# A change to a kernel

A Trainium2 kernel in raw Bass. Each change is traced through the code before it is run; then its result is given, and at the end why.

## The inputs

From the reference program:

~~~python
kernel_name = 'mk_vit_tower_d1_tok_img1024_r4_b16b6e'
~~~

The reference program's inputs, by name, type and shape:

~~~text
x: float32 [32, 3, 224, 224]
L0_tok_W: float32 [256, 588]
L0_tok_b: float32 [256]
L0_attn_wq: float32 [256, 256]
L0_attn_wk: float32 [256, 64]
L0_attn_wv: float32 [256, 64]
L0_attn_wo: float32 [256, 256]
L0_ffn_clip_x: float32 [1]
L0_ffn_clip_down: float32 [1]
L0_ffn_w_gate: float32 [704, 256]
L0_ffn_w_up: float32 [704, 256]
L0_ffn_w_down: float32 [256, 704]
~~~

## The kernel

This version passes the check below. Parts that the changes do not touch are left out, as marked.

~~~python
from contextlib import ExitStack
import numpy as np
import concourse.bass as bass
from concourse import mybir
F32 = mybir.dt.float32
BF16 = mybir.dt.bfloat16
FP16 = mybir.dt.float16
INT8 = mybir.dt.int8
ALU = mybir.AluOpType
ACT = mybir.ActivationFunctionType
AX = mybir.AxisListType
P = 128
IMAGES, CHANNELS, PATCH, GRID = 32, 3, 14, 16
TOKENS = GRID * GRID
TB = TOKENS // P
D = 256
DC = D // P
K_PATCH = CHANNELS * PATCH * PATCH
KC = -(-(K_PATCH + 1) // P)
K_LAST = K_PATCH + 1 - (KC - 1) * P
HEADS, KV, HD = 16, 4, 16
GROUPS = HEADS // KV
QK = HEADS + KV
QKV_COLS = (HEADS + 2 * KV) * HD
I = 704
IM = -(-I // P)
IH = I - (IM - 1) * P
EPS = 1e-5
QMAX = 127.0
PARTS = ((0, 0), (0, 1), (1, 0))
ROUND = 1.5 * 2.0 ** 23
MASKED = -1e30
FAR = 60000.0
W_UNIT = 64.0
M_UNIT = 64.0
SCALE = HD ** -0.5
PAIRS_U = 6
PAIRS_S = HEADS // 2
UNIT_TILES = [(0, 0), (1, 0), (1, 1)]
GT = 512
NG = IMAGES * TOKENS // GT
GTT = GT // P
A_HALVES = ((0, 3 * GT), (3 * GT, (IM - 1) * GT + GT // 2))
A_COLS = (IM - 1) * GT + GT // 2
POOL_M = (1, 4)
DVE_M = (0, 2, 3, 5)
class Image:
    def __init__(self, pair, offset):
        self.pair, self.offset = pair, offset
        self.known = isinstance(pair, int)
        self.n = 2 * pair + offset
        self.parity = offset % 2
        self.half = pair + offset // 2
    def __add__(self, k):
        return Image(self.pair, self.offset + k)
    def exists(self):
        return not self.known or 0 <= self.n < IMAGES
FIRST_LOOPED, LOOPED_PAIRS = 4, (IMAGES - 8) // 2
LEAD_IN = [Image(0, n) for n in range(-2, FIRST_LOOPED)]
LEAD_OUT = [Image(0, n) for n in range(FIRST_LOOPED + 2 * LOOPED_PAIRS, IMAGES + 1)]
def over_images(eng, step):
    for x in LEAD_IN:
        step(x)
    with eng.Fori(0, LOOPED_PAIRS) as i:
        step(Image(i, FIRST_LOOPED))
        step(Image(i, FIRST_LOOPED + 1))
    for x in LEAD_OUT:
        step(x)
def wait(eng, sem, value):
    if isinstance(value, int) and value <= 0:
        return
    eng.wait_ge(sem, value)
JOBS = [("patch", 0), ("o_t", 0), ("o_t", 1), ("qkv", 0), ("qkv", 1), ("out", 0)]
PLACE = {"patch": 2, "qkv": 2, "o_t": -1, "out": -1}
PER_IMAGE = {"patch": 1, "qkv": 2, "o_t": 2, "out": 1}
def vit_layer(nc, x_t, w_emb, w_qkv, w_o, w_gate, w_up, w_down, clips, rope, eye, tri, out):
    with ExitStack() as ctx:
        def sem(name):
            return ctx.enter_context(nc.semaphore(name))
        def sb(name, shape, dt):
            return ctx.enter_context(nc.sbuf_tensor(name, shape, dt))
        act_all = sb("act_all", [P, NG * A_COLS], F32)
        wg_t = sb("wg_t", [P, DC, I], BF16)[:, :, :]
        wu_t = sb("wu_t", [P, DC, I], BF16)[:, :, :]
        wd_t = sb("wd_t", [P, IM, D], BF16)
        w_scale = sb("w_scale", [P, 2 * IM + DC], F32)
        down_row = sb("down_row", [P, D], F32)
        peak = sb("peak", [P, 32], F32)
        small = sb("small", [P, 18], F32)
        round_bias = small[:, 17:18]
        gate_scale = sb("gate_scale", [P, 2 * IM], F32)
        eye_k = sb("eye_k", [P, P], F32)
        eye_b = sb("eye_b", [P, P], BF16)
        ffn = sb("ffn", [P, 5120], F32)
        H_AT = NG * A_COLS - IMAGES * TB * D
        h_all = act_all[:, H_AT:NG * A_COLS]
        at = [0]
        def part(cols, dt=F32, rows=P):
            words = cols if dt == F32 else cols // 2
            view = act_all[0:rows, at[0]:at[0] + words]
            at[0] += words
            assert at[0] <= H_AT
            return view if dt == F32 else view.bitcast(dt)
        xt = [part(KC * TOKENS).rearrange("p (c t) -> p c t", c=KC) for _ in range(2)]
        x_parts = [part(2 * KC * TOKENS, FP16).rearrange("p (s c t) -> p s c t", s=2, c=KC) for _ in range(2)]
        we = part(2 * KC * D, FP16).rearrange("p (s c e) -> p s c e", s=2, c=KC)
        wqkv = part(2 * DC * QKV_COLS, FP16).rearrange("p (s c e) -> p s c e", s=2, c=DC)
        wo = part(2 * DC * D, FP16).rearrange("p (s c e) -> p s c e", s=2, c=DC)
        raw = act_all[:, NG * A_COLS - KC * D - DC * QKV_COLS - DC * D:NG * A_COLS]
        raw_we = raw[:, 0:KC * D].rearrange("p (c e) -> p c e", c=KC)
        raw_wqkv = raw[:, KC * D:KC * D + DC * QKV_COLS].rearrange("p (c e) -> p c e", c=DC)
        raw_wo = raw[:, KC * D + DC * QKV_COLS:KC * D + DC * QKV_COLS + DC * D].rearrange("p (c e) -> p c e", c=DC)
        h_parts = part(2 * TB * D, FP16).rearrange("p (s e) -> p s e", s=2)
        h_t = part(2 * DC * TOKENS, FP16).rearrange("p (s b c t) -> p s b c t", s=2, b=TB, c=DC)
        qkv = part(TB * QKV_COLS).rearrange("p (b e) -> p b e", b=TB)
        rot_a = part(TB * QK * HD).rearrange("p (b h d) -> p b h d", b=TB, h=QK)
        rot_b = part(TB * QK * HD).rearrange("p (b h d) -> p b h d", b=TB, h=QK)
        qk = part(TB * QK * HD).rearrange("p (b h d) -> p b h d", b=TB, h=QK)
        qk_of_qkv = qkv[:, :, 0:QK * HD].rearrange("p b (h d) -> p b h d", h=QK)
        rope_s = part(2 * TB * HD).rearrange("p (s b h d) -> p s b h d", s=2, b=TB, h=1)
        stacks = [part(TB * QK * 64, FP16).rearrange("p (b h k) -> p b h k", b=TB, h=QK) for _ in range(2)]
# ... lines 122 to 128 left out
        on = part(TB * D).rearrange("p (b e) -> p b e", b=TB)
# ... lines 130 to 152 left out
        down_n = part(DC * I).rearrange("p (c i) -> p c i", c=DC)
        down_q = part(DC * I, BF16).rearrange("p (c i) -> p c i", c=DC)
        w_inv = part(2 * IM + DC)
        down_diag = part(DC * P).rearrange("p (c h) -> p c h", c=DC)
        ones = part(P)
        x8 = [ffn[:, 256 * k:256 * (k + 1)].bitcast(INT8) for k in range(2)]
        xq = [ffn[:, 512 + 512 * k:1024 + 512 * k].bitcast(BF16).rearrange("p (t e) -> p t e", t=GTT)
              for k in range(2)]
        xq_t = [ffn[:, 1536 + 512 * k:2048 + 512 * k].bitcast(BF16).rearrange("p (b c t) -> p b c t", b=GTT, c=DC)
                for k in range(2)]
        silu = [ffn[:, 2560 + 512 * k:3072 + 512 * k] for k in range(3)]
        up_sb = [ffn[:, 4096 + 512 * k:4608 + 512 * k] for k in range(2)]
        h_in = [ffn[:, 1024 * k:1024 * (k + 1)].rearrange("p (t e) -> p t e", t=GTT) for k in range(4)]
        scaled = ffn[:, 4096:5120]
        q8 = [w.rearrange("p c i -> p (c i)").bitcast(INT8) for w in (wg_t, wu_t)]
        aq = [act_all[:, A_COLS // 2 * k:A_COLS // 2 * (k + 1)].bitcast(BF16) for k in range(2)]
        pair = [ctx.enter_context(nc.psum_tensor(f"pair{k}", [P, 1024], F32)) for k in range(4)]
        bank = [pair[k // 2][:, 512 * (k % 2):512 * (k % 2 + 1)] for k in range(8)]
        shared = bank[0:2]
        st_bank = bank[2:4]
        max_bank = bank[4:6]
        o_bank = bank[6:8]
        emb_loaded = sem("emb_loaded")
        consts_loaded = sem("consts_loaded")
        ffn_loaded = sem("ffn_loaded")
        waits_passed = sem("waits_passed")
        consts_ready = sem("consts_ready")
        prep = sem("prep")
        weights_quantised = sem("weights_quantised")
        weights_turned = sem("weights_turned")
        weights_ready = sem("weights_ready")
        xt_loaded = [sem("xt_loaded0"), sem("xt_loaded1")]
        weights_high = sem("weights_high")
        weights_split = sem("weights_split")
        x_high_ready = sem("x_high_ready")
        x_low_ready = sem("x_low_ready")
        on_high_ready = sem("on_high_ready")
        done = {k: sem(f"{k}_done") for k in PLACE}
        read = {k: sem(f"{k}_read") for k in PLACE}
        max_turned = [sem("max_turned0"), sem("max_turned1")]
        first_turned = [sem("first_turned0"), sem("first_turned1")]
        second_turned = [sem("second_turned0"), sem("second_turned1")]
        on_low_ready = sem("on_low_ready")
        on_turned = [sem("on_turned0"), sem("on_turned1")]
        stats_done = sem("stats_done")
        var_ready = sem("var_ready")
        rstd_ready = sem("rstd_ready")
        h_high_ready = sem("h_high_ready")
        h_low_ready = sem("h_low_ready")
        h_turned = [sem("h_turned0"), sem("h_turned1")]
        centre_done = sem("centre_done")
        centred = sem("centred")
        v_ready = sem("v_ready")
        rot_a_ready = sem("rot_a_ready")
        rot_b_ready = sem("rot_b_ready")
        qk_ready = sem("qk_ready")
        high_ready = sem("high_ready")
        low_ready = sem("low_ready")
        stack_copied = sem("stack_copied")
        unit_scored = sem("unit_scored")
        unit_reduced = sem("unit_reduced")
        max_merged = sem("max_merged")
        max_ready = sem("max_ready")
        scored = sem("scored")
        exp_done = sem("exp_done")
        masked = sem("masked")
        pv_done = sem("pv_done")
        o_copied = sem("o_copied")
        sums_ready = sem("sums_ready")
        h1_stored = [sem("h1_stored0"), sem("h1_stored1")]
        stats2_done = sem("stats2_done")
        var2_ready = sem("var2_ready")
        rstd2_ready = sem("rstd2_ready")
        xn2_ready = sem("xn2_ready")
        peak_ready = sem("peak_ready")
        scales = sem("scales")
# ... lines 229 to 252 left out
        CONSTS, FFN_WEIGHTS = 16 * 6, 16 * 7
        out_rows = out.rearrange("b (t p) e -> p b t e", p=P)
        out_grp = out.rearrange("(g a) (t p) e -> p g (a t) e", p=P, a=2)
        def fence(eng):
            eng.sem_inc(waits_passed, 1)
        def h_of(img, tb=None):
            if tb is None:
                return h_all[:, bass.ds(img.n * (TB * D), TB * D)]
            return h_all[:, bass.ds(img.n * (TB * D) + tb * D, D)]
        block = ctx.enter_context(nc.Block())
        @block.sync
        def _(sp):
            def load_x(par, n):
                sp.dma_start(xt[par], x_t[n]).then_inc(xt_loaded[par], 16)
# ... lines 267 to 282 left out
            def store_h1(n, k):
                sp.wait_ge(read["out"], n + 1)
                sp.dma_start(out_rows[:, bass.ds(n, 1)] if not isinstance(n, int) else out_rows[:, n:n + 1],
                             h1[k].rearrange("p (a t) e -> p a t e", a=1)).then_inc(h1_stored[k], 16)
            sp.dma_start(down_n, w_down.rearrange("(c p) i -> p c i", p=P)).then_inc(ffn_loaded, 16)
            def next_x(n):
                sp.wait_ge(x_high_ready, n - 1)
                sp.wait_ge(x_low_ready, n - 1)
                load_x(n % 2, n)
            def turn_h(n):
                sp.wait_ge(h_low_ready, n + 1)
                if n > 0:
                    sp.wait_ge(done["qkv"], n * 2)
                sp.dma_start_transpose(h_t.rearrange("p s b c t -> p (s b c) t"),
                                       h_parts.rearrange("p s e -> p (s e)")).then_inc(h_turned[n % 2], 16)
            def turn_max(n):
                sp.wait_ge(high_ready, n + 1)
                if n > 0:
                    sp.wait_ge(unit_scored, n * PAIRS_U)
                sp.dma_start_transpose(max_op.rearrange("p b g t -> p (b g) t"),
                                       max_stack.rearrange("p b h k -> p (b h k)")).then_inc(max_turned[n % 2], 16)
            def turn_stack(n):
                sp.wait_ge(stack_copied, n + 1)
                sp.wait_ge(low_ready, n + 1)
                sp.wait_ge(max_ready, n + 1)
                if n >= 2:
                    sp.wait_ge(scored, (n - 1) * PAIRS_S)
                for first, last, turned in ((4, 10, first_turned), (0, 4, second_turned)):
                    for tb in range(TB):
                        sp.dma_start_transpose(
                            qk_op[n % 2][:, first:last, tb * P:(tb + 1) * P],
                            stacks[n % 2][:, tb, 2 * first:2 * last, :].rearrange("p h k -> p (h k)")
                        ).then_inc(turned[n % 2], 16)
            def turn_on(n):
                sp.wait_ge(on_low_ready, n + 1)
                if n > 0:
                    sp.wait_ge(done["out"], n)
                sp.dma_start_transpose(on_t.rearrange("p s b c t -> p (s b c) t"),
                                       on_parts.rearrange("p s e -> p (s e)")).then_inc(on_turned[n % 2], 16)
            def step(x):
                v, z, y, w = (x + 5).exists(), (x + 2).exists(), (x + 1).exists(), (x + -1).exists()
                if z:
                    turn_h(x.n + 2)
                if w:
                    turn_on(x.n - 1)
                if v:
                    next_x(x.n + 5)
                if w:
                    store_h1(x.n - 1, (x.n - 1) % 2)
                if y:
                    turn_stack(x.n + 1)
                if z:
                    turn_max(x.n + 2)
            next_x(2)
            for n in range(-2, IMAGES + 1):
                step(Image(0, n))
            for k in range(2):
                sp.wait_ge(h1_stored[k], 8 * IMAGES)
            def turn_x(g, k):
                if g == 0:
                    sp.wait_ge(xq_first_ready, 1)
                else:
                    sp.wait_ge(xq_ready, g)
                if g >= 2:
                    sp.wait_ge(up_done, (g - 1) * IM)
                sp.dma_start_transpose(xq_t[k].rearrange("p b c t -> p (b c) t"),
                                       xq[k].rearrange("p t e -> p (t e)")).then_inc(xq_turned[k], 16)
            for g in range(NG):
                turn_x(g, g % 2)
            for k in range(2):
                sp.wait_ge(xq_turned[k], 8 * NG)
            sp.wait_ge(act_ready, len(DVE_M) * NG)
            sp.wait_ge(act_by_pool, len(POOL_M) * NG)
            def load_g(g, slot):
                sp.dma_start(h_in[slot], out_grp[:, g]).then_inc(g_loaded[slot], 16)
            def store_g(turn, slot, load=True):
                g = 4 * turn + slot
                sp.wait_ge(y_ready, g + 1)
                sp.dma_start(out_grp[:, g], h_in[slot]).then_inc(y_stored[slot], 16)
                if load:
                    other = (slot + 2) % 4
                    sp.wait_ge(y_stored[other], 16 * (turn if slot < 2 else turn + 1))
                    load_g(g + 2, other)
            for g in range(4):
                load_g(g, g)
            for g in range(4):
                store_g(0, g, load=(g >= 2))
            with sp.Fori(1, NG // 4 - 1) as i:
                for slot in range(4):
                    store_g(i, slot)
            for slot in range(4):
                store_g(NG // 4 - 1, slot, load=(slot < 2))
            for slot in range(4):
                sp.wait_ge(y_stored[slot], 16 * (NG // 4))
        @block.tensor
        def _(pe):
            def take_bank(img, job):
                at = JOBS.index(job)
                x, back = img + -PLACE[job[0]], 2
                while back < 4 * len(JOBS):
                    turn, place = divmod(at - back, len(JOBS))
                    kind, nth = JOBS[place]
                    last = x + (PLACE[kind] + turn)
                    if last.exists():
                        wait(pe, read[kind], last.n * PER_IMAGE[kind] + (nth + 1))
                        break
                    back += 2
                return shared[at % 2]
            def patch(x, tb):
                z = x + 2
                b = shared[JOBS.index(("patch", 0)) % 2][:, tb * D:(tb + 1) * D]
                if tb == 0:
                    take_bank(z, ("patch", 0))
                if x.known and z.n == 0 and tb == 0:
                    pe.wait_ge(weights_split, 1)
                if tb == 0:
                    pe.wait_ge(x_high_ready, z.n + 1)
                    pe.wait_ge(x_low_ready, z.n + 1)
                xs = x_parts[z.parity]
                for c in range(KC):
                    k = P if c < KC - 1 else K_LAST
                    for sx, sw in PARTS:
                        mm = pe.matmul(b, xs[0:k, sx, c, tb * P:(tb + 1) * P], we[0:k, sw, c, :],
                                       start=(c == 0 and (sx, sw) == PARTS[0]),
                                       stop=(c == KC - 1 and (sx, sw) == PARTS[-1]))
                if tb == TB - 1:
                    mm.then_inc(done["patch"], 1)
            def project(x, tb):
                z = x + 2
                b = take_bank(z, ("qkv", tb))
                pe.wait_ge(h_turned[z.parity], z.half * 16 + 16)
                if x.known and z.n == 0 and tb == 0:
                    pe.wait_ge(weights_split, 3)
                for c in range(DC):
                    for sx, sw in PARTS:
                        mm = pe.matmul(b[:, 0:QKV_COLS], h_t[:, sx, tb, c, :], wqkv[:, sw, c, :],
                                       start=(c == 0 and (sx, sw) == PARTS[0]),
                                       stop=(c == DC - 1 and (sx, sw) == PARTS[-1]))
                mm.then_inc(done["qkv"], 1)
            def unit_pair(x, p):
                y = x + 1
                qt, kt = UNIT_TILES[p // 2]
                if x.known and y.n == 0 and p == 0:
                    pe.wait_ge(weights_ready, 2)
                if p == 0:
# ... lines 428 to 474 left out
            def o_turn(x, tb):
                w = x + -1
                b = take_bank(w, ("o_t", tb))
                if tb == 0:
                    pe.wait_ge(o_copied, w.n * 2 + 2)
                for g in range(GROUPS):
                    mm = pe.transpose(b[:, g * P:(g + 1) * P], o_sb[:, g, tb * P:(tb + 1) * P], eye_f)
                mm.then_inc(done["o_t"], 1)
            def out_project(x):
                w = x + -1
                b = take_bank(w, ("out", 0))
                pe.wait_ge(on_turned[w.parity], w.half * 16 + 16)
                for tb in range(TB):
                    for c in range(DC):
                        for sx, sw in PARTS:
                            mm = pe.matmul(b[:, tb * D:(tb + 1) * D], on_t[:, sx, tb, c, :],
                                           wo[:, sw, c, :], start=(c == 0 and (sx, sw) == PARTS[0]),
                                           stop=(c == DC - 1 and (sx, sw) == PARTS[-1]))
                mm.then_inc(done["out"], 1)
            def turn_weights(k):
                pe.wait_ge(weights_quantised, k + 1)
# ... lines 496 to 518 left out
            def centre_weights():
                pe.wait_ge(consts_ready, 1)
                for c in range(DC):
                    mm = pe.matmul(bank[2][:, 0:QKV_COLS], ones, raw_wqkv[:, c, :], start=(c == 0),
                                   stop=(c == DC - 1))
                mm.then_inc(centre_done, 1)
            centre_weights()
            def step(x):
                z, y, w = (x + 2).exists(), (x + 1).exists(), (x + -1).exists()
                X = x.exists()
                if z:
                    patch(x, 0)
                if w:
                    attend(x + -1, 1)
                if z:
                    patch(x, 1)
                if X:
                    score_pair(x, 0)
                if y:
                    unit_pair(x, 0)
                if X:
                    score_pair(x, 1)
                if w:
                    o_turn(x, 0)
                if w:
                    o_turn(x, 1)
                if X:
                    score_pair(x, 2)
                if y:
                    unit_pair(x, 1)
                if X:
                    score_pair(x, 3)
                if y:
                    unit_pair(x, 2)
                if z:
                    project(x, 0)
                if X:
                    score_pair(x, 4)
                if y:
                    unit_pair(x, 3)
                if z:
                    project(x, 1)
                if X:
                    attend(x, 0)
                    score_pair(x, 5)
                if y:
                    unit_pair(x, 4)
                if X:
                    score_pair(x, 6)
                if w:
                    out_project(x)
                if y:
                    unit_pair(x, 5)
                if X:
                    score_pair(x, 7)
                if x.known and x.n == -2:
                    turn_weights(0)
                    turn_weights(1)
                    turn_weights(2)
            over_images(pe, step)
            def spread_peak(col):
                pe.matmul(bank[1][:, 0:P], small[:, col:col + 1].to_broadcast([P, P]), eye_k[:, :],
                          start=True, stop=True, skip_group_check=True).then_inc(peak_spread, 1)
# ... lines 582 to 617 left out
            spread_peak(8)
            def down(g, k):
                if not isinstance(g, int) or g >= 2:
                    pe.wait_ge(down_scaled, g - 1)
                for m in range(IM):
                    if m % 3 == 0:
                        pe.wait_ge(aq_ready, g * 2 + (m // 3 + 1))
                    for t in range(GTT):
                        b = bank[2 * k + t // 2][:, (t % 2) * D:(t % 2 + 1) * D]
                        if m < IM - 1:
                            o = m * GT + t * P
                            lhs, rhs = aq[k][:, o:o + P], wd_t[:, m, :]
                        else:
                            rows, o = slice(IH * (t // 2), IH * (t // 2) + IH), m * GT + (t % 2) * P
                            lhs, rhs = aq[k][rows, o:o + P], wd_t[rows, m, :]
                        mm = pe.matmul(b, lhs, rhs, start=(m == 0 and t % 2 == 0), stop=(m == IM - 1),
                                       skip_group_check=True)
                mm.then_inc(down_done, 1)
            down(0, 0)
            down(1, 1)
            with pe.Fori(1, NG // 2) as i:
                down(2 * i, 0)
                down(2 * i + 1, 1)
        @block.scalar
        def _(act):
            def embedded(x):
                z = x + 2
                act.wait_ge(done["patch"], z.n + 1)
                fence(act)
                act.activation(h_of(z), shared[JOBS.index(("patch", 0)) % 2][:, :],
                               ACT.Copy, scale=1.0 / W_UNIT).then_inc(read["patch"], 1)
                wait(act, h_turned[z.parity - 1], (z + -1).half * 16 + 16)
                act.wait_ge(read["patch"], z.n + 1)
                fence(act)
                act.activation(h_parts[:, 0], h_of(z), ACT.Copy).then_inc(h_high_ready, 1)
            def x_high(x):
                v = x + 3
                act.wait_ge(xt_loaded[v.parity], v.half * 16 + 16)
                wait(act, done["patch"], v.n - 1)
                act.activation(x_parts[v.parity][:, 0], xt[v.parity], ACT.Copy).then_inc(x_high_ready, 1)
            def projected(x, tb):
                z = x + 2
                act.wait_ge(done["qkv"], z.n * 2 + (tb + 1))
                if tb == 0:
                    act.wait_ge(rstd_ready, z.n + 1)
                    wait(act, rot_a_ready, z.n)
                    wait(act, rot_b_ready, z.n)
                    wait(act, v_ready, z.n)
                act.activation(qkv[:, tb, :], shared[JOBS.index(("qkv", tb)) % 2][:, 0:QKV_COLS],
                               ACT.Copy, scale=rstd[:, tb:tb + 1]).then_inc(read["qkv"], 1)
            def values(x):
                y = x + 1
                act.wait_ge(read["qkv"], y.n * 2 + 2)
                wait(act, pv_done, y.n * 2 - 2)
                act.activation(v_aug[y.parity][:, :, :, 0:HD],
                               qkv[:, :, QK * HD:QKV_COLS].rearrange("p b (h d) -> p b h d", h=KV),
                               ACT.Copy).then_inc(v_ready, 1)
            def high(x):
                z = x + 2
                act.wait_ge(qk_ready, z.n + 1)
                wait(act, max_turned[z.parity - 1], (z + -1).half * 16 + 16)
                wait(act, stack_copied, z.n)
                wait(act, low_ready, z.n)
                act.activation(max_stack[:, :, :, 0:16], qk[:, :, :, :], ACT.Copy).then_inc(high_ready, 1)
            def exp_pair(x, i):
                act.wait_ge(scored, x.n * PAIRS_S + (i + 1))
                if i % 4 == 0:
                    wait(act, pv_done, x.n * 2 + (i // 4 - 1))
                o = 2 * (i % 4)
                act.activation(probs[i // 4][:, o:o + 2, 0:3, :].rearrange("p h k s -> p h (k s)"),
                               pair[1][:, :].rearrange("p (h c) -> p h c", h=2)[:, :, 0:3 * P],
                               ACT.Exp, scale=SCALE).then_inc(exp_done, 1)
            def o_copy(img, b):
                act.wait_ge(pv_done, img.n * 2 + (b + 1))
                if b == 0:
                    wait(act, done["o_t"], img.n * 2)
                act.activation(o_sb[:, 2 - 2 * b:4 - 2 * b, :].rearrange("p g t -> p (g t)"), o_bank[b][:, :],
                               ACT.Copy).then_inc(o_copied, 1)
            def on_high(x):
                w = x + -1
                act.wait_ge(read["o_t"], w.n * 2 + 2)
                wait(act, on_turned[w.parity - 1], (w + -1).half * 16 + 16)
                act.activation(on_parts[:, 0], on.rearrange("p b e -> p (b e)"), ACT.Copy).then_inc(on_high_ready, 1)
            def weights_turned_copy():
                for k, t in enumerate((wg_t, wu_t)):
                    act.wait_ge(weights_turned, k + 1)
                    for c in range(DC):
                        op = act.activation(t[:, c, :], bank[2 + 2 * k + c][:, 0:I // 2].bitcast(BF16), ACT.Copy)
                op.then_inc(weights_ready, 1)
# ... lines 707 to 716 left out
            def step(x):
                v, z, y, w = (x + 3).exists(), (x + 2).exists(), (x + 1).exists(), (x + -1).exists()
                X = x.exists()
                if w:
                    o_copy(x + -1, 1)
                if z:
                    embedded(x)
                if X:
                    exp_pair(x, 0)
                    exp_pair(x, 1)
                if y:
                    values(x)
                if X:
                    exp_pair(x, 2)
                if v:
                    x_high(x)
                if X:
                    exp_pair(x, 3)
                if w:
                    on_high(x)
                if X:
                    exp_pair(x, 4)
                if z:
                    projected(x, 0)
                    projected(x, 1)
                if X:
                    exp_pair(x, 5)
                    o_copy(x, 0)
                    exp_pair(x, 6)
                    exp_pair(x, 7)
                if z:
                    high(x)
                if x.known and x.n == -2:
                    weights_turned_copy()
            over_images(act, step)
            act.activation(small[:, 14:15], small[:, 0:1], ACT.Silu)
            def widen_first():
                act.wait_ge(x_first_quantised, 1)
                act.activation(xq[0].rearrange("p t e -> p (t e)"), x8[0], ACT.Copy).then_inc(xq_first_ready, 1)
            def copy_up(g, m):
                j = POOL_M.index(m)
                act.wait_ge(up_done, g * IM + (m + 1))
                wait(act, act_by_pool, g * len(POOL_M) + (j - 1))
                act.activation(up_sb[j], bank[5 + m % 3][:, :], ACT.Copy, scale=gate_scale[:, IM + m:IM + m + 1]
                               ).then_inc(up_copied, 1)
# ... lines 762 to 781 left out
            def widen(g, k):
                for half, (lo, hi) in enumerate(A_HALVES):
                    if isinstance(g, int) and g == 0:
                        act.wait_ge(a_quantised, 2)
                    else:
                        act.wait_ge(a_quantised, g * 2 + (half + 1))
                    if half == 0 and (not isinstance(g, int) or g >= 2):
                        act.wait_ge(down_done, g - 1)
                    act.activation(aq[k][:, lo:hi], q8[k][:, lo:hi], ACT.Copy).then_inc(aq_ready, 1)
            widen(0, 0)
            widen(1, 1)
            with act.Fori(1, NG // 2) as i:
                widen(2 * i, 0)
                widen(2 * i + 1, 1)
        @block.gpsimd
        def _(pool):
            def mask(x, r):
                pool.wait_ge(exp_done, x.n * PAIRS_S + (r + 1))
                fence(pool)
                p = diagonals[r // 4][:, 4 * (r % 4):4 * (r % 4) + 4, :]
                pool.affine_select(out=p, in_=p, pattern=[[0, 4], [1, P]], compare_op=ALU.is_ge,
                                   fill=0.0, base=0, channel_multiplier=-1).then_inc(masked, 1)
            def rotate(x):
                z = x + 2
                pool.wait_ge(read["qkv"], z.n * 2 + 2)
                wait(pool, qk_ready, z.n)
                pool.tensor_tensor(rot_a, qk_of_qkv, rope_s[:, 0].to_broadcast([P, TB, QK, HD]),
                                   ALU.mult).then_inc(rot_a_ready, 1)
            def rotate_cross(x):
                z = x + 2
                pool.wait_ge(read["qkv"], z.n * 2 + 2)
                wait(pool, qk_ready, z.n)
                for half in range(2):
                    to = slice(8 * half, 8 * half + 8)
                    of = slice(8 - 8 * half, 16 - 8 * half)
                    op = pool.tensor_tensor(rot_b[:, :, :, to], qk_of_qkv[:, :, :, of],
                                            rope_s[:, 1, :, :, to].to_broadcast([P, TB, QK, 8]), ALU.mult)
                op.then_inc(rot_b_ready, 1)
            def flat(t):
                return t.rearrange("p b h d -> p (b h d)")
            def add_rotated(x):
                z = x + 2
                wait(pool, high_ready, z.n)
                wait(pool, low_ready, z.n)
                pool.wait_ge(rot_b_ready, z.n + 1)
                pool.wait_ge(rot_a_ready, z.n + 1)
                pool.tensor_tensor(flat(qk), flat(rot_a), flat(rot_b), ALU.add).then_inc(qk_ready, 1)
            def x_low(v):
                pool.wait_ge(x_high_ready, v.n + 1)
                pool.tensor_tensor(x_parts[v.parity][:, 1], xt[v.parity], x_parts[v.parity][:, 0],
                                   ALU.subtract).then_inc(x_low_ready, 1)
            def power(ready, n, to, of, signal, rows=None):
                pool.wait_ge(ready, n + 1)
                if rows is not None:
                    wait(pool, rows, n * 2)
                pool.tensor_tensor(to, of, neg_half, ALU.pow).then_inc(signal, 1)
            pool.wait_ge(consts_ready, 1)
            def step(x):
                v, z, w = (x + 3).exists(), (x + 2).exists(), (x + -1).exists()
                X = x.exists()
                if z:
                    power(var_ready, (x + 2).n, rstd, var, rstd_ready, read["qkv"])
                if X:
                    mask(x, 0)
                    mask(x, 1)
                    mask(x, 2)
                    mask(x, 3)
                if v:
                    x_low(x + 3)
                if X:
                    mask(x, 4)
                if z:
                    rotate_cross(x)
                if X:
                    mask(x, 5)
                if z:
                    rotate(x)
                if X:
                    mask(x, 6)
                if z:
                    add_rotated(x)
                if X:
                    mask(x, 7)
                if w:
                    power(var2_ready, (x + -1).n, rstd2s, var2, rstd2_ready)
            over_images(pool, step)
            def quantise_x(g):
                k = g % 2
                if g >= 3:
                    pool.wait_ge(xq_ready, g - 2)
                if g == 2:
                    pool.wait_ge(xq_first_ready, 1)
                pool.tensor_scalar(x8[k], h_all[:, g * GTT * D:(g + 1) * GTT * D], small[:, 7:8], 0.0,
                                   ALU.mult, ALU.add).then_inc(x_quantised, 1)
            def widen_x(g):
                k = g % 2
                pool.wait_ge(x_quantised, g)
                if g >= 2:
                    pool.wait_ge(xq_turned[k], 16 * (g // 2))
                pool.tensor_scalar(xq[k].rearrange("p t e -> p (t e)"), x8[k], 1.0, 0.0, ALU.mult, ALU.add
                                   ).then_inc(xq_ready, 1)
            def multiply(g, m):
                j = POOL_M.index(m)
                pool.wait_ge(up_copied, g * len(POOL_M) + (j + 1))
                pool.wait_ge(silu_ready, g * IM + (m + 1))
                o = g * A_COLS + m * GT
                pool.tensor_tensor(act_all[:, o:o + GT], up_sb[j], silu[m % 3], ALU.mult).then_inc(act_by_pool, 1)
# ... lines 889 to 891 left out
            for k in range(2):
                pool.wait_ge(h1_stored[k], 8 * IMAGES)
            for g in range(NG):
                if g + 2 < NG:
# ... lines 896 to 901 left out
        def _(dve):
            steps = [0]
            def link(op):
                steps[0] += 1
                op.then_inc(prep, 1)
                dve.wait_ge(prep, steps[0])
            def weights_low(nth, parts, raw_):
                dve.wait_ge(weights_high, nth)
                flat_ = "p c e -> p (c e)"
                dve.scalar_tensor_tensor(parts[:, 1].rearrange(flat_), raw_.rearrange(flat_), W_UNIT,
                                         parts[:, 0].rearrange(flat_), ALU.mult, ALU.subtract).then_inc(
                                             weights_split, 1)
# ... lines 914 to 948 left out
            FFN = ((gate_n, gate_q, IM), (up_n, up_q, IM), (down_n, down_q, DC))
# ... lines 950 to 962 left out
                    dve.engine_nop().then_inc(weights_quantised, 1)
                else:
                    for c in range(DC):
                        op = dve.tensor_scalar(down_diag[:, c, :], eye_f, w_scale[:, 2 * IM + c:2 * IM + c + 1],
                                               None, ALU.mult)
                    op.then_inc(weights_quantised, 1)
            def low(x):
                z = x + 2
                stack = stacks[z.parity]
                dve.wait_ge(high_ready, z.n + 1)
                wait(dve, first_turned[z.parity], z.half * 32)
                wait(dve, second_turned[z.parity], z.half * 32)
                fence(dve)
                dve.tensor_tensor(stack[:, :, 0:HEADS, 32:48], qk[:, :, 0:HEADS, :],
                                  max_stack[:, :, 0:HEADS, 0:16], ALU.subtract)
                dve.tensor_tensor(stack[:, :, HEADS:QK, 0:16], qk[:, :, HEADS:QK, :],
                                  max_stack[:, :, HEADS:QK, 0:16], ALU.subtract).then_inc(low_ready, 1)
            def fill_stack(x):
                z = x + 2
                stack = stacks[z.parity]
                dve.wait_ge(high_ready, z.n + 1)
                wait(dve, first_turned[z.parity], z.half * 32)
                wait(dve, second_turned[z.parity], z.half * 32)
                fence(dve)
                for heads, first in ((slice(0, HEADS), 0), (slice(HEADS, QK), 16)):
                    for tb in range(TB):
                        n_ = heads.stop - heads.start
                        op = dve.tensor_copy(
                            stack[:, tb, heads, first:first + 32].rearrange("p h (a d) -> p h a d", a=2),
                            max_stack[:, tb, heads, 0:16].rearrange("p h (a d) -> p h a d", a=1).to_broadcast(
                                [P, n_, 2, 16]))
                op.then_inc(stack_copied, 1)
            def reduce_pair(x, p):
                y = x + 1
                to = [row_max[:, 0, :], row_max1[:, 0, :], row_max1[:, 1, :]][p // 2]
                first = 2 * (p % 2)
                dve.wait_ge(unit_scored, y.n * PAIRS_U + (p + 1))
                dve.tensor_reduce(to.rearrange("p (g k) -> p k g", g=GROUPS)[:, first:first + 2, :],
                                  pair[2][:, :].rearrange("p (k g t) -> p k g t", k=2, g=GROUPS), AX.X,
                                  ALU.max).then_inc(unit_reduced, 1)
            def merge_maxima(x):
                y = x + 1
                dve.wait_ge(unit_reduced, y.n * PAIRS_U + PAIRS_U)
                dve.tensor_tensor(row_max[:, 1, :], row_max1[:, 0, :], row_max1[:, 1, :], ALU.max).then_inc(
                    max_merged, 1)
            def maxima_to_stack(x):
                y = x + 1
                dve.wait_ge(max_merged, y.n + 1)
                dve.tensor_scalar(stacks[y.parity][:, :, 0:HEADS, 48], row_max, 1.0 / M_UNIT, None, ALU.mult).then_inc(
                    max_ready, 1)
            def h_low(x):
                z = x + 2
                dve.wait_ge(h_high_ready, z.n + 1)
                dve.tensor_tensor(h_parts[:, 1], h_of(z), h_parts[:, 0], ALU.subtract).then_inc(h_low_ready, 1)
            def turned_down():
                dve.wait_ge(weights_turned, 3)
                dve.tensor_copy(wd_t[:, 0:4, :].rearrange("p m h -> p (m h)"), bank[6][:, :].bitcast(BF16))
                dve.tensor_copy(wd_t[:, 4:6, :].rearrange("p m h -> p (m h)"), bank[7][:, 0:D].bitcast(BF16))
                dve.tensor_copy(down_row[:, :], bank[7][:, D:2 * D]).then_inc(weights_ready, 1)
            def norm_stats(x):
                z = x + 2
                dve.wait_ge(read["patch"], z.n + 1)
                fence(dve)
                for tb in range(TB):
                    dve.bn_stats(stats[:, tb, :], h_of(z, tb)).then_inc(stats_done, 1)
            def norm_moments(x):
                z = x + 2
                dve.wait_ge(stats_done, z.n * 5 + 2)
                fence(dve)
                for tb in range(TB):
                    dve.bn_aggr(mv[:, tb, :], stats[:, tb, :]).then_inc(stats_done, 1)
            def norm_var(x):
                z = x + 2
                dve.wait_ge(stats_done, z.n * 5 + 4)
                wait(dve, rstd_ready, z.n)
                dve.tensor_scalar(var, mv[:, :, 1], EPS, W_UNIT * W_UNIT, ALU.add, ALU.mult).then_inc(var_ready, 1)
                dve.engine_nop().then_inc(stats_done, 1)
            def o_sums(x, tb):
                w = x + -1
                dve.wait_ge(done["o_t"], w.n * 2 + (tb + 1))
                o = shared[JOBS.index(("o_t", tb)) % 2][:, :].rearrange("p (h d) -> p h d", h=HEADS)
                dve.reciprocal(sums[:, tb], o[:, :, HD:HD + 1]).then_inc(sums_ready, 1)
            def o_normalise(x, tb):
                w = x + -1
                o = shared[JOBS.index(("o_t", tb)) % 2][:, :].rearrange("p (h d) -> p h d", h=HEADS)
                dve.wait_ge(sums_ready, w.n * 2 + (tb + 1))
                if tb == 0:
                    wait(dve, on_high_ready, w.n)
                    wait(dve, on_low_ready, w.n)
                dve.tensor_tensor(on[:, tb, :].rearrange("p (h d) -> p h d", h=HEADS), o[:, :, 0:HD],
                                  sums[:, tb].to_broadcast([P, HEADS, HD]),
                                  ALU.mult).then_inc(read["o_t"], 1)
            def residual(x):
                w = x + -1
                wait(dve, h1_stored[w.parity], w.half * 16)
                dve.wait_ge(done["out"], w.n + 1)
                fence(dve)
                dve.scalar_tensor_tensor(h1[w.parity].rearrange("p b e -> p (b e)"),
                                         shared[JOBS.index(("out", 0)) % 2][:, :], 1.0 / W_UNIT, h_of(w),
                                         ALU.mult, ALU.add).then_inc(read["out"], 1)
            def on_low(x):
                w = x + -1
                dve.wait_ge(on_high_ready, w.n + 1)
                dve.tensor_tensor(on_parts[:, 1], on.rearrange("p b e -> p (b e)"), on_parts[:, 0],
                                  ALU.subtract).then_inc(on_low_ready, 1)
            def norm2_stats(x):
                w = x + -1
                dve.wait_ge(read["out"], w.n + 1)
                fence(dve)
                for tb in range(TB):
                    dve.bn_stats(stats2[:, tb, :], h1[w.parity][:, tb, :]).then_inc(stats2_done, 1)
            def norm2_moments(x):
                w = x + -1
                dve.wait_ge(stats2_done, w.n * 5 + 2)
                fence(dve)
                for tb in range(TB):
                    dve.bn_aggr(mv2[:, tb, :], stats2[:, tb, :]).then_inc(stats2_done, 1)
            def norm2_var(x):
                w = x + -1
                dve.wait_ge(stats2_done, w.n * 5 + 4)
                dve.tensor_scalar(var2, mv2[:, :, 1], EPS, None, ALU.add).then_inc(var2_ready, 1)
                dve.engine_nop().then_inc(stats2_done, 1)
            def normalise2(x):
                w = x + -1
                dve.wait_ge(rstd2_ready, w.n + 1)
                for tb in range(TB):
                    dve.tensor_scalar(h_of(w, tb), h1[w.parity][:, tb, :], mv2[:, tb, 0:1], rstd2s[:, tb:tb + 1],
                                      ALU.subtract, ALU.mult).then_inc(xn2_ready, 1)
            def peak_of(x):
                w = x + -1
                dve.wait_ge(xn2_ready, w.n * 2 + 2)
                fence(dve)
                dve.tensor_reduce(peak[:, bass.ds(w.n, 1)], h_of(w), AX.X, ALU.max,
                                  apply_absolute_value=True).then_inc(peak_ready, 1)
            def step(x):
                z, y, w = (x + 2).exists(), (x + 1).exists(), (x + -1).exists()
                if z:
                    norm_stats(x)
                if w:
                    o_sums(x, 0)
                    o_normalise(x, 0)
                    o_sums(x, 1)
                    o_normalise(x, 1)
                if z:
                    h_low(x)
                    norm_moments(x)
                    norm_var(x)
                if x.known and x.n == -2:
                    quantise_weights(0)
                    quantise_weights(1)
                    quantise_weights(2)
                if y:
                    reduce_pair(x, 0)
                    reduce_pair(x, 1)
                if w:
                    on_low(x)
                if y:
                    reduce_pair(x, 2)
                    reduce_pair(x, 3)
                    reduce_pair(x, 4)
                if w:
                    residual(x)
                if y:
                    reduce_pair(x, 5)
                    merge_maxima(x)
                    maxima_to_stack(x)
                if w:
                    norm2_stats(x)
                    norm2_moments(x)
                    norm2_var(x)
                if z:
                    low(x)
                    fill_stack(x)
                if w:
                    normalise2(x)
                    peak_of(x)
                if x.known and x.n == -2:
                    turned_down()
            over_images(dve, step)
            dve.wait_ge(peak_ready, IMAGES)
            dve.tensor_reduce(small[:, 4:5], peak[:, 0:IMAGES], AX.X, ALU.max).then_inc(scales, 1)
            dve.wait_ge(peak_spread, 1)
            link(dve.tensor_reduce(small[:, 5:6], bank[1][:, 0:P], AX.X, ALU.max))
# ... lines 1146 to 1152 left out
            def product(g, m):
                cols = GT if m < IM - 1 else GT // 2
                dve.wait_ge(up_done, g * IM + (m + 1))
                dve.wait_ge(silu_ready, g * IM + (m + 1))
                dve.scalar_tensor_tensor(act_all[:, bass.ds(g * A_COLS + m * GT, cols)],
                                         bank[5 + m % 3][:, 0:cols], gate_scale[:, IM + m:IM + m + 1],
                                         silu[m % 3][:, 0:cols], ALU.mult, ALU.mult).then_inc(act_ready, 1)
            def act_peak_of(g, part_):
                first, last = ((0, 3), (3, IM))[part_]
                cols = min(last * GT, A_COLS) - first * GT
                dve.wait_ge(act_by_pool, g * len(POOL_M) + (part_ + 1))
                dve.wait_ge(act_ready, g * len(DVE_M) + 2 * (part_ + 1))
                fence(dve)
                dve.tensor_reduce(peak[:, bass.ds(2 * g + part_, 1)],
                                  act_all[:, bass.ds(g * A_COLS + first * GT, cols)], AX.X,
                                  ALU.max, apply_absolute_value=True)
            def pass_b(g):
                product(g, 0)
                if not isinstance(g, int) or g >= 1:
                    act_peak_of(g - 1, 1)
                product(g, 2)
                product(g, 3)
                act_peak_of(g, 0)
                product(g, 5)
            for k in range(2):
                dve.wait_ge(h1_stored[k], 8 * IMAGES)
            pass_b(0)
            with dve.Fori(1, NG) as g:
# ... lines 1181 to 1190 left out
            def quantise(g, k, half):
                lo, hi = A_HALVES[half]
                if half == 0 and (not isinstance(g, int) or g >= 2):
                    dve.wait_ge(aq_ready, g * 2 - 2)
                dve.tensor_scalar(q8[k][:, lo:hi], act_all[:, bass.ds(g * A_COLS + lo, hi - lo)], small[:, 13:14],
                                  QMAX, ALU.mult, ALU.min).then_inc(a_quantised, 1)
            def scale_down(g, k):
                dve.wait_ge(down_done, g + 1)
                if not isinstance(g, int) or g >= 1:
                    dve.wait_ge(y_ready, g)
                dve.tensor_tensor(scaled.rearrange("p (a e) -> p a e", a=GTT),
                                  pair[k][:, :].rearrange("p (a e) -> p a e", a=GTT),
                                  down_row[:, :].rearrange("p (a e) -> p a e", a=1).to_broadcast([P, GTT, D]),
                                  ALU.mult).then_inc(down_scaled, 1)
            def add_h(g, slot):
                dve.wait_ge(down_scaled, g + 1)
                y = h_in[slot].rearrange("p t e -> p (t e)")
                dve.tensor_tensor(y, y, scaled, ALU.add).then_inc(y_ready, 1)
            def pass_c(turn, slot, ahead=True):
                g, k = 4 * turn + slot, slot % 2
                scale_down(g, k)
                if ahead:
                    quantise(g + 2, k, 0)
                dve.wait_ge(g_loaded[slot], turn * 16 + 16)
                add_h(g, slot)
                if ahead:
                    quantise(g + 2, k, 1)
# ... lines 1218 to 1228 left out
def kernel(**inputs):
# ... lines 1230 to 1232 left out
    x, w, b = a["x"], a["L0_tok_W"], a["L0_tok_b"]
    px = x.reshape(IMAGES, CHANNELS, GRID, PATCH, GRID, PATCH).transpose(0, 1, 3, 5, 2, 4)
    px = px.reshape(IMAGES, K_PATCH, TOKENS)
    pad = KC * P - K_PATCH - 1
    px = np.concatenate([px, np.ones((IMAGES, 1, TOKENS), x.dtype), np.zeros((IMAGES, pad, TOKENS), x.dtype)], 1)
    px = px.reshape(IMAGES, KC, P, TOKENS).transpose(0, 2, 1, 3)
    we = np.concatenate([w.T, b[None, :], np.zeros((pad, D), w.dtype)], 0).reshape(KC, P, D).transpose(1, 0, 2)
    def by_rows(m):
        return m.reshape(DC, P, -1).transpose(1, 0, 2)
    wqkv = by_rows(np.concatenate([a["L0_attn_wq"], a["L0_attn_wk"], a["L0_attn_wv"]], 1))
    clips = np.concatenate([a["L0_ffn_clip_x"], a["L0_ffn_clip_down"]])[None, :].repeat(P, 0)
# ... lines 1244 to 1256 left out
    for name, v in ins.items():
        v = np.ascontiguousarray(v)
        arrays[name] = v
        args.append(nc.dram_tensor(name, v.shape, mybir.dt.from_np(v.dtype), kind="ExternalInput").ap())
    args.append(nc.dram_tensor("out", (IMAGES, TOKENS, D), F32, kind="ExternalOutput").ap())
    vit_layer(nc, *args)
    r = _run(nc, [arrays], core_ids=[0])
    return r.results[0]["out"]
~~~

## The check

Each version is built for the chip and then run in the instruction-level simulator with its race detector on. The run must end, and the outputs must be finite and agree with the reference within bounds. A version can fail by a data race, a semaphore race, a deadlock, NaN or inf, wrong values, a read of memory that it has not written, or a refusal by the build. The simulator fills memory that was never written with NaN and refuses most reads of bytes that still belong to an earlier tile.

## Change 1, to the kernel above

~~~diff
--- before.py
+++ after.py
@@ -55,9 +55,9 @@
         return Image(self.pair, self.offset + k)
     def exists(self):
         return not self.known or 0 <= self.n < IMAGES
-FIRST_LOOPED, LOOPED_PAIRS = 4, (IMAGES - 8) // 2
-LEAD_IN = [Image(0, n) for n in range(-2, FIRST_LOOPED)]
-LEAD_OUT = [Image(0, n) for n in range(FIRST_LOOPED + 2 * LOOPED_PAIRS, IMAGES + 1)]
+FIRST_STEP, FIRST_LOOPED, LOOPED_PAIRS = -3, 6, (IMAGES - 10) // 2
+LEAD_IN = [Image(0, n) for n in range(FIRST_STEP, FIRST_LOOPED)]
+LEAD_OUT = [Image(0, n) for n in range(FIRST_LOOPED + 2 * LOOPED_PAIRS, IMAGES + 3)]
 def over_images(eng, step):
     for x in LEAD_IN:
         step(x)
@@ -71,7 +71,7 @@
         return
     eng.wait_ge(sem, value)
 JOBS = [("patch", 0), ("o_t", 0), ("o_t", 1), ("qkv", 0), ("qkv", 1), ("out", 0)]
-PLACE = {"patch": 2, "qkv": 2, "o_t": -1, "out": -1}
+PLACE = {("patch", 0): 2, ("qkv", 0): 2, ("qkv", 1): 2, ("o_t", 0): -1, ("o_t", 1): -1, ("out", 0): -1}
 PER_IMAGE = {"patch": 1, "qkv": 2, "o_t": 2, "out": 1}
 def vit_layer(nc, x_t, w_emb, w_qkv, w_o, w_gate, w_up, w_down, clips, rope, eye, tri, out):
     with ExitStack() as ctx:
@@ -187,8 +187,8 @@
         x_high_ready = sem("x_high_ready")
         x_low_ready = sem("x_low_ready")
         on_high_ready = sem("on_high_ready")
-        done = {k: sem(f"{k}_done") for k in PLACE}
-        read = {k: sem(f"{k}_read") for k in PLACE}
+        done = {k: sem(f"{k}_done") for k in PER_IMAGE}
+        read = {k: sem(f"{k}_read") for k in PER_IMAGE}
         max_turned = [sem("max_turned0"), sem("max_turned1")]
         first_turned = [sem("first_turned0"), sem("first_turned1")]
         second_turned = [sem("second_turned0"), sem("second_turned1")]
@@ -334,7 +334,7 @@
                 if z:
                     turn_max(x.n + 2)
             next_x(2)
-            for n in range(-2, IMAGES + 1):
+            for n in range(FIRST_STEP, IMAGES + 3):
                 step(Image(0, n))
             for k in range(2):
                 sp.wait_ge(h1_stored[k], 8 * IMAGES)
@@ -378,11 +378,11 @@
         def _(pe):
             def take_bank(img, job):
                 at = JOBS.index(job)
-                x, back = img + -PLACE[job[0]], 2
+                x, back = img + -PLACE[job], 2
                 while back < 4 * len(JOBS):
                     turn, place = divmod(at - back, len(JOBS))
                     kind, nth = JOBS[place]
-                    last = x + (PLACE[kind] + turn)
+                    last = x + (PLACE[JOBS[place]] + turn)
                     if last.exists():
                         wait(pe, read[kind], last.n * PER_IMAGE[kind] + (nth + 1))
                         break
~~~

### Trace

1. The diff, hunk by hunk.
 - Constants: `FIRST_STEP = -3`, `FIRST_LOOPED = 6`, `LOOPED_PAIRS = 11`. `LEAD_IN` runs -3..5 and `LEAD_OUT` runs from 28 to `IMAGES + 2`. This touches the steps of PE, ACT, Pool and DVE.
 - `PLACE` is keyed by job pair, with the same numbers.
 - `done` and `read` are built from `PER_IMAGE`.
 - The SP loop becomes `range(FIRST_STEP, IMAGES + 3)`. It touches `xt`, `xt_loaded` and the SP transposes of `step`.
 - `take_bank` looks up `PLACE[job]` and `PLACE[JOBS[place]]`.

2. Range of the dynamic loop. Before: lead-in -2..5 was split as -2..3, loop 4..27 (12 pairs), lead-out 28..32. After: lead-in -3..5, loop with i = 0..10 giving n = 6..27, lead-out from 6 + 22 = 28 to 34. Every image step is taken exactly once, in order. In the loop `exists()` is always true. The largest forward look on ACT and Pool is x+3 = 30, and the smallest backward look is 5, so all are real images. With offset 6, `parity` is 0 and `half` is i+3 = n/2, and offset 7 gives parity 1 and half i+3. This place closes.

3. `PLACE` keys. `take_bank(z, ("qkv", 1))` formerly used `PLACE["qkv"]` = 2, and now uses `PLACE[("qkv", 1)]` = 2. For `("patch", 0)`, at = 0, back = 2 gives divmod(-2, 6) = (-1, 4), which is `("qkv", 1)`, with last = x + (2-1), as before. `JOBS[place]` is always a key, since both job lists hold the same six pairs. `kind` and `nth` still come from `kind, nth = JOBS[place]`. No printed line looks up `PLACE[kind]` any more. Closed.

4. Semaphore names. `PER_IMAGE` has keys patch, qkv, o_t, out: the same four, in the dictionary order of old `PLACE` up to arrangement (patch, qkv, o_t, out). The names `patch_done` and so on are unchanged. Closed.

5. The added late steps, x = 33 and 34. On PE, z = x+2, y = x+1, X = x and w = x-1 = 32, 33, and all fail `0 <= self.n < IMAGES`. ACT, Pool, DVE and SP use the same tests, so nothing is issued. The one-off bodies ask for `x.n == -2`, which is still met once. Closed.

6. The added early step, x = -3, on PE and DVE. z = -1, y = -2 and w = -4 do not exist, so both issue nothing.

7. The same step on ACT and Pool. Here `v = (x + 3).exists()` asks for image 0, which exists. ACT issues `x_high(x)` with v.n = 0: it waits `xt_loaded[0]` >= 16 and writes `x_parts[0][:, 0]`. Pool issues `x_low(x + 3)`, reading `xt[0]` and writing `x_parts[0][:, 1]`. In the earlier version the first v was 1 at x = -2, yet PE's `patch` for image 0 waits `x_high_ready` >= 1 and reads `x_parts[0]`. So image 0 was split by lines before the loops. The printed Pool code before `over_images(pool, step)` has only `pool.wait_ge(consts_ready, 1)`. The lines that may do it (707 to 716 on ACT, 914 to 948 on DVE) are left out. No hunk removes any of them, but their exact content is not used for the verdict.

8. The same step on SP. Are its duties new or duplicated? The printed lines are:
 `next_x(2)`
 `for n in range(FIRST_STEP, IMAGES + 3): step(Image(0, n))`
 In `step`, `v = (x + 5).exists()`, and at x = -3 that is Image(0, 2), known, 0 <= 2 < 32, so true. z, y and w are false. So `next_x(x.n + 5)` is `next_x(2)`, and the call just above the loop stays as context. Image 2 is loaded twice.

9. Is there something between the two loads? `next_x(2)` emits `sp.wait_ge(x_high_ready, 1)`, `sp.wait_ge(x_low_ready, 1)`, and `load_x(0, 2)`, which is a DMA into `xt[0]` incrementing `xt_loaded[0]` by 16. The second call emits the same two waits, already met by the first, and the same DMA. No wait on `xt_loaded[0]` stands between them. The Trainium skill's page "DMA: Bandwidth & Descriptors" states that two DMAs through the same engine or queue are not ordered, and that only the full completion semaphore orders them. The two writes to all of `xt[0]` are therefore unordered. The bytes are equal, but the accesses are still a write against a write.

10. What do readers see? `xt_loaded[0]` gets 16 from image 0, then 16 + 16 from the two loads of image 2. ACT's `x_high` for v.n = 2 at x = -1 waits `half * 16 + 16` = 32. That value can be reached when one of the loads has finished, or by a mixture of partial engine increments, while the other still writes `xt[0]`. ACT then reads `xt[0]`, and Pool's `x_low` reads it too, against a DMA in flight. The same page warns of exactly this sharing of one semaphore by two DMAs in flight.

11. Later trips. `next_x(4)` at x = -1 waits `x_high_ready` >= 3 and writes `xt[0]`. ACT's wait for image 4 is 48, which is already the sum of 16 + 32 from the earlier loads. So ACT can copy `xt[0]` for image 4 before that load lands. The shift never goes away for even images: a middle trip, v.n = 16, waits 144 while 144 is present before its own load. Odd images keep the right counts in `xt_loaded[1]`. If timing lets stale rows through, the values would also be wrong.

12. Could a hang come first? All the counts involved are too high rather than too low, and the waits are `wait_ge`. The first SP wait asks for 1 on both x semaphores, which step x = -3 or the preload supplies. Nothing printed blocks for ever.

13. Would a build rule refuse it? The added instructions are copies of existing forms, with the same operands and tiles. No space is added.

14. Weighing. The certain fault is the second `load_x(0, 2)`, issued with no wait for the first: two DMA writes into `xt[0]` that nothing orders, followed by reads released by a count of 32 that does not cover both. A repeated split of image 0, if the preload exists as step 7 infers, adds unordered accesses to `xt[0]` and `x_parts[0]`. The ambiguous meeting of `xt_loaded[0]` at 32 is a semaphore race that ranks behind, since its wait comes after both DMAs have been issued. Wrong values come later still. The forecast is a data race.

Verdict before the run: it fails with a data race (chance of passing: 3 in 100).

### Result

The version failed with a data race.

~~~text
RaceCondition: Single-core race (core 0)
WRITE(act_all) without proper synchronization with prior op WRITE(act_all) that updates xt_loaded0 to 32, but this WRITE only waited on xt_loaded0 >= 16. Both are SDMA packets (numbered per (queue, engine) ring, over the whole run, in the order their producers registered them): prior is packets on HWDGE queue of SP (qSPDynamicHW) engines 0,1,2,3,4,5,6,7,8,9,10,11,12,13,14,15 (#16 on engine 0); current is packets on HWDGE queue of SP (qSPDynamicHW) engines 0,1,2,3,4,5,6,7,8,9,10,11,12,13,14,15 (#17 on engine 0): same ring (engine 0), but no packet from #16 up to (not including) #17 carries DMB  [cut]
Prior Instruction I-70 :  SP DMACopy wait:S[x_low_ready]>=1 out=[dt.float32@act_all_set:[[45056, 128], [1, 1280]]] in=[dt.float32@x_t_set+327680:[[1280, 128], [1, 1280]]] queue=qSPDynamicHW mode=Copy oob_is_err=True cce_op=AluOpType.bypass single_packet=False ant_dge_precooked=True  update:S[xt_loaded0]+=16
Current Instruction I-73 :  SP DMACopy wait:S[x_low_ready]>=1 out=[dt.float32@act_all_set:[[45056, 128], [1, 1280]]] in=[dt.float32@x_t_set+327680:[[1280, 128], [1, 1280]]] queue=qSPDynamicHW mode=Copy oob_is_err=True cce_op=AluOpType.bypass single_packet=False ant_dge_precooked=True  update:S[xt_loaded0]+=16
~~~

## Trying a fix

Steps 8 and 9 found it: I-70 and I-73 are both image 2's load into `xt[0]`; the first raises `xt_loaded0` to 32. One load must go; keeping the step's preserves `FIRST_STEP`. Step 7's repeated image 0 split, likely preloaded in left-out lines, needs guards too.

~~~diff
--- before.py
+++ after.py
@@ -334,5 +334,4 @@
                 if z:
                     turn_max(x.n + 2)
-            next_x(2)
             for n in range(FIRST_STEP, IMAGES + 3):
                 step(Image(0, n))
@@ -729,5 +728,5 @@
                 if X:
                     exp_pair(x, 2)
-                if v:
+                if v and not (x.known and x.n == FIRST_STEP):
                     x_high(x)
                 if X:
@@ -847,5 +846,5 @@
                     mask(x, 2)
                     mask(x, 3)
-                if v:
+                if v and not (x.known and x.n == FIRST_STEP):
                     x_low(x + 3)
                 if X:
~~~

Image 2 is loaded once, so `xt_loaded[0]` reaches 32 by that load and 48 by image 4. ACT and Pool again begin with image 1 at x = -2, so `x_high_ready` and `x_low_ready` count one per image. The risk is that the left-out lines do not split image 0, which would leave the first wait unmet. The base version, whose printed steps never split image 0, makes that unlikely. Chance of passing: 94 in 100.

The patched version passed the check.

The pass confirms the three hunks together, not singly; the patched version was not run on a chip. The patch cures the fault: image 2 has one load, made at x = -3, and the new range and `PLACE` keys stay. ACT and Pool now do nothing in that step. Their guards rest on a split of image 0 inferred in left-out lines; the pass fits it. The printed lines show no further place to mend.

## Why change 1 failed

The deciding rule comes from the Trainium skill's page "DMA: Bandwidth & Descriptors": writes of DMAs on one queue or engine are not ordered by sharing it, and what a kernel's author has to order them is a wait on the full completion count. Before the change the SP loop began at -2, where its first load was image 3, so image 2 was loaded once.

A chip could be harmed (not run). The two writes carry equal bytes, but the surplus of 16 lets `x_high` read `xt[0]` for a later even image before its load lands.

The trace in hindsight. The forecast was right. Steps 8 and 9 decided it, by setting the kept `next_x(2)` beside the call at x = -3 with no completion wait between them.

Step 2 is false in "the smallest backward look is 5": `on_high` on ACT uses `(w + -1).half`, which at x = 6 is image 4. That is still a real image, so the step's closure stands. Its "lead-in -2..5" for the version before is wrong too: with `FIRST_LOOPED` at 4 that lead-in was -2..3, as the rest of the sentence has it.

The counts 32, 48 and 144 in steps 10 and 11 recount correctly, given one earlier load of image 0. The surplus on `xt_loaded[0]` is absent from the patched version.

Step 7 and its use in step 14 infer a split of image 0 in left-out lines. The patched version passed with the printed steps skipping image 0, which supports that inference. The message does not report the repeated split, and its order relative to the DMA pair is unsettled.

To carry over. When a software-pipelined loop is started earlier, evaluate every look-ahead guard at the new first step and compare it with the prologue calls kept outside the loop. A load issued by both leaves its completion semaphore one load ahead, and its two DMA writes are unordered unless something that proves the first one complete, such as a wait on its full completion, stands between them.
